# A change to a kernel

A Trainium2 kernel in Tile for eight cores. Each change is traced through the code before it is run; then its result is given, and at the end why.

## The inputs

From the reference program:

~~~python
kernel_name = 'mk_adaln_d1_jaxref_r8_23ed2e'
~~~

The reference program's inputs, by name, type and shape, before any split over the cores:

~~~text
L0_attn_x: bfloat16 [2, 1024, 256]
L0_attn_Wq: bfloat16 [256, 256]
L0_attn_Wk: bfloat16 [256, 256]
L0_attn_Wv: bfloat16 [256, 256]
L0_attn_Wo: bfloat16 [256, 256]
L0_attn_Wg1: bfloat16 [256, 16]
L0_attn_Wg2: bfloat16 [16, 256]
L0_attn_norm_weight: bfloat16 [256]
L0_ffn_gate_w: bfloat16 [16, 256]
L0_ffn_expert_gate_up: bfloat16 [16, 352, 256]
L0_ffn_expert_down: bfloat16 [16, 256, 176]
L0_ffn_shared_gate_up: bfloat16 [1408, 256]
L0_ffn_shared_down: bfloat16 [256, 704]
L0_ffn_shared_gate_vec: bfloat16 [1, 256]
L0_c: bfloat16 [2, 256]
L0_wmod: bfloat16 [256, 1536]
~~~

## The kernel

This version passes the check below.

~~~python
import ml_dtypes
import numpy as np
import concourse.bass as bass
from concourse import mybir
from concourse.libnrt import (
    TRN2_NUM_CORES_PER_NODE,
    PhysicalAddress,
    get_dma_mask_from_physical,
    logical_to_physical_core_id,
)
from concourse.kernels.custom_comms.operand import DstId, remote_transfer
BF = mybir.dt.bfloat16
F32 = mybir.dt.float32
ALU = mybir.AluOpType
ACT = mybir.ActivationFunctionType
AX = mybir.AxisListType
P = 128
ALL = ("core_a", "core_b", "hbm")
W = (1, 1, 3, 3, 8, 2)
def input_shard_spec():
    return {
        "L0_attn_x": ("core_a", ("core_b", "hbm"), None),
        "L0_c": ("core_a", None),
        "L0_ffn_expert_gate_up": (ALL, None, None),
        "L0_ffn_expert_down": (ALL, None, None),
        "L0_ffn_shared_gate_up": (ALL, None),
        "L0_ffn_shared_down": (None, ALL),
    }
def _tables():
    lam = -(2.0 ** (-8.0 * (np.arange(16, dtype=np.float64) + 1.0) / 16))
    theta = 10000.0 ** (-2.0 * np.arange(8, dtype=np.float64) / 16)
    per = np.zeros((8, P, 2834))
    rot = per[:, :, :2048].reshape(8, P, 2, 2, 512)
    i = np.arange(P)
    for r in range(8):
        for t in range(2):
            n = (r % 4) * 256 + t * 128 + i
            ang = (n[:, None].astype(np.float32) * theta[None].astype(np.float32)).astype(np.float64)
            c, s = np.cos(ang), np.sin(ang)
            cc = np.concatenate([c, c], 1)
            ss = np.concatenate([s, -s], 1)
            for side, sg in ((0, 1.0), (1, -1.0)):
                dec = np.exp(sg * lam[None, :] * (i[:, None] - 63.5))
                for k, tab in ((0, cc), (1, ss)):
                    rot[r, :, t, k, side * 256:(side + 1) * 256] = (dec[:, :, None] * tab[:, None, :]).reshape(P, 256)
    per[:, :, :2048] = rot.reshape(8, P, 2048)
    lam_hd = lam[np.arange(256) // 16]
    for r in range(8):
        b, j = divmod(r, 4)
        for i2 in range(j):
            s0 = (b * 4 + i2) * 16
            per[r, s0:s0 + 16, 2048:2304] = np.exp(lam_hd * (256.0 * (j - 1 - i2) + 64.5))[None]
    hd = np.arange(P) // 16
    bd = (hd[:, None] == hd[None, :]).astype(np.float64)
    tabs = []
    for pw in (0.0, 128.0, 191.5, 63.5):
        t = np.zeros((P, 2, P))
        for half in range(2):
            t[:, half, :] = bd * np.exp(lam[half * 8 + hd] * pw)[:, None]
        tabs.append(t.reshape(P, 256))
    causal = (np.arange(P)[:, None] <= np.arange(P)[None, :]).astype(np.float64)
    e16 = (np.arange(P)[:, None] % 16 == np.arange(P)[None, :] % 16).astype(np.float64)
    par = np.stack([(hd % 2 == 0), (hd % 2 == 1)], 1).astype(np.float64)
    sel = np.zeros((P, 3, P))
    for v in range(2):
        sel[2 * hd + v, v, np.arange(P)] = 1
    sel[16, 2, :] = 1
    per[:, :, 2304:] = np.concatenate([tabs[2], tabs[3], e16[:, 0:16], par], 1)[None]
    cst = np.concatenate([np.tile(causal, (1, 4)), tabs[0], tabs[1], e16, sel.reshape(P, 384)], 1)
    f = lambda a: np.ascontiguousarray(a).astype(ml_dtypes.bfloat16)
    return f(per), f(cst)
def kernel(tc, ins, outs):
    nc = tc.nc
    x_d, c_d = ins["L0_attn_x"], ins["L0_c"]
    out = outs[0]
    per_np, cst_np = _tables()
    per_d = nc.inline_tensor(per_np, name="per_tab")
    cst_d = nc.inline_tensor(cst_np, name="cst_tab")
    NCST = cst_np.shape[1]
    groups = [list(range(8))]
    ET = mybir.EngineType
    mm, tp = nc.tensor.matmul, nc.tensor.transpose
    V, S, G = nc.vector, nc.scalar, nc.gpsimd
    with (
        tc.sbuf_pool(name="cp", bufs=1) as cp,
        tc.sbuf_pool(name="wk", bufs=2) as wk,
        tc.sbuf_pool(name="sgp", bufs=4) as sgp,
        tc.psum_pool(name="ps", bufs=6) as ps,
        tc.psum_pool(name="pacc", bufs=2) as pacc,
        tc.manual_schedule(engines={ET.PE, ET.DVE, ET.Activation, ET.Pool}),
    ):
        def psum(shape, dt=F32, name="ps"):
            return ps.tile(shape, dt, name=name, tag="ps")
        junk = []
        def warm(n):
            for _ in range(n):
                mm(junk[-1][:, 0:256], lhsT=ident, rhs=wqk[:, 0, 0:256], start=True, stop=True, skip_group_check=True)
        sb = lambda shape, name, dt=BF: cp.tile(shape, dt, name=name)
        gun = sb([88, 10, 256], "gun")
        dn = sb([P, 2, 512], "dn")
        xs = sb([P, 2, 256], "xs")
        cst = sb([P, NCST], "cst")
        cT = sb([P, 2], "cT")
        wmod = sb([P, 2, 1536], "wmod")
        wqk = sb([P, 2, 512], "wqk")
        wv = sb([P, 2, 256], "wv")
        wo = sb([P, 2, 256], "wo")
        wg1 = sb([P, 2, 16], "wg1")
        wg2 = sb([16, 256], "wg2")
        nw = sb([P, 2], "nw")
        per = sb([P, 2834], "per")
        gwn = sb([17, 256], "gwn")
        dm = sb([P, 4], "dm", F32)
        dmo = sb([P, 8], "dmo", F32)
        ident_t = sb([P, P], "ident_t")
        oA = [sb([P, 8, 256], f"oA{t}") for t in range(2)]
        guT1 = sb([P, 16, 2, 22], "guT1")
        guT2 = sb([P, 16, 2, 22], "guT2")
        guT3 = sb([P, 32, 2, 6], "guT3")
        dT = sb([P, 4, 256], "dT")
        guA1 = sb([P, 8, 704], "guA1")
        guA2 = sb([P, 8, 704], "guA2")
        guA3 = sb([P, 8, 384], "guA3")
        dA = [sb([P, 8 * 256], f"dA{i}") for i in range(4)]
        eS = sb([16, 256], "eS")
        eA = sb([P, 256], "eA")
        V.memset(dm[:, 0:1], 0.0)
        V.memset(dm[:, 1:2], 1e-5)
        V.memset(dm[:, 2:3], 4e-6)
        zcol, eps5, eps6 = dm[:, 0:1], dm[:, 1:2], dm[:, 2:3]
        V.memset(dn[:, :, 176:192], 0.0)
        V.memset(dn[:, :, 456:512], 0.0)
        V.memset(oA[0][:], 0.0)
        V.memset(oA[1][:], 0.0)
        wm_d = ins["L0_wmod"].rearrange("(k p) n -> p k n", p=P)
        gu_d = ins["L0_ffn_expert_gate_up"].rearrange("e (t p) h -> e p t h", p=88)
        k_d = lambda n: ins[n].rearrange("(k p) n -> p k n", p=P)
        sy = nc.sync
        sy.dma_start(out=xs[:], in_=x_d[0].rearrange("(t p) h -> p t h", p=P))
        nc.scalar.dma_start(out=cT[:], in_=c_d[0].rearrange("(k p) -> p k", p=P))
        S.activation(out=dmo[:, 0:1], in_=zcol, func=ACT.Silu)
        G.memset(ident_t[:], 0.0)
        G.affine_select(out=ident_t[:], in_=ident_t[:], pattern=[[-1, P]], compare_op=ALU.not_equal, fill=1.0, base=0, channel_multiplier=1)
        ident = ident_t[:]
        sy.dma_start(out=wmod[:, :, 0:512], in_=wm_d[:, :, 0:512])
        sy.dma_start(out=gun[:, 0:4, :], in_=gu_d[0])
        sy.dma_start(out=wqk[:, :, 0:256], in_=k_d("L0_attn_Wq"))
        sy.dma_start(out=wqk[:, :, 256:512], in_=k_d("L0_attn_Wk"))
        pid = nc.gpsimd.partition_id()
        G.dma_start(out=per[:], in_=per_d[bass.ds(pid, 1), :, :].rearrange("o p n -> (o p) n"))
        sy.dma_start(out=wv[:], in_=k_d("L0_attn_Wv"))
        sy.dma_start(out=gun[:, 4:8, :], in_=gu_d[1])
        sy.dma_start(out=gun[:, 8:10, :], in_=ins["L0_ffn_shared_gate_up"].rearrange("(t p) h -> p t h", p=88))
        sy.dma_start(out=cst[:], in_=cst_d[:, :])
        sy.dma_start(out=wg1[:], in_=k_d("L0_attn_Wg1"))
        sy.dma_start(out=wg2[:], in_=ins["L0_attn_Wg2"][:, :])
        sy.dma_start(out=wmod[:, :, 512:1536], in_=wm_d[:, :, 512:1536])
        sy.dma_start(out=wo[:], in_=k_d("L0_attn_Wo"))
        sy.dma_start(out=nw[:], in_=ins["L0_attn_norm_weight"].rearrange("(k p) -> p k", p=P))
        ed = ins["L0_ffn_expert_down"].rearrange("e (k p) f -> e p k f", p=P)
        for e in range(2):
            sy.dma_start(out=dn[:, :, e * 192:e * 192 + 176], in_=ed[e])
        sy.dma_start(out=dn[:, :, 368:456], in_=ins["L0_ffn_shared_down"].rearrange("(k p) f -> p k f", p=P))
        sy.dma_start(out=gwn[0:16, :], in_=ins["L0_ffn_gate_w"][:, :])
        sy.dma_start(out=gwn[16:17, :], in_=ins["L0_ffn_shared_gate_vec"][:, :])
        rot = per[:, 0:2048].rearrange("p (t k n) -> p t k n", t=2, k=2)
        coef = per[:, 2048:2304]
        causal = cst[:, 0:512]
        tab = lambda ap: ap.rearrange("p (a b) -> p a b", a=2)
        bd0, bd128 = tab(cst[:, 512:768]), tab(cst[:, 768:1024])
        e16 = cst[:, 1024:1152]
        sel = cst[0:17, 1152:1536].rearrange("p (v m) -> p v m", v=3)
        bd191, bd63 = tab(per[:, 2304:2560]), tab(per[:, 2560:2816])
        sel16 = per[:, 2816:2832]
        par = per[:, 2832:2834]
        parF = sb([P, 2], "parF", F32)
        nwF = sb([P, 2], "nwF", F32)
        with tc.collective(
            replica_groups=groups,
            shared_outs=[eA[:], guA1[:], guA2[:], guA3[:]] + [d[:] for d in dA] + [o[:] for o in oA],
            sems=7,
        ) as cc:
            sc = sb([P, 2], "sc")
            S.activation(out=sc[:], in_=cT[:], func=ACT.Silu)
            modT = sb([P, 8], "modT", F32)
            def mod_mm(base_chunk):
                pm = psum([P, 4])
                for i in range(4):
                    col = base_chunk * 256 + i * 128
                    for k in range(2):
                        mm(pm[:, i:i + 1], lhsT=wmod[:, k, col:col + 128], rhs=sc[:, k:k + 1], start=(i == 0 and k == 0), stop=(i == 3 and k == 1))
                return pm
            def mod_evac(pm, dst):
                V.tensor_copy(out=modT[:, dst:dst + 2], in_=pm[:, 0:2])
                V.tensor_scalar(out=modT[:, dst + 2:dst + 4], in0=pm[:, 2:4], scalar1=1.0, scalar2=None, op0=ALU.add)
            st = sb([P, 4, 6], "st", F32)
            mv = sb([P, 4, 2], "mv", F32)
            rs = sb([P, 4], "rs", F32)
            xn = sb([P, 4, 256], "xn")
            for t in range(2):
                V.bn_stats(out=st[:, t, :], in_=xs[:, t, :])
            for t in range(2):
                V.bn_aggr(out=mv[:, t, :], in_=st[:, t, :])
            S.activation(out=rs[:, 0:2], in_=mv[:, 0:2, 1], func=ACT.Abs_reciprocal_sqrt, bias=eps5)
            S.activation(out=dmo[:, 1:2], in_=rs[:, 0:1], func=ACT.Silu)
            mod_evac(mod_mm(0), 0)
            for t in range(2):
                V.tensor_scalar(out=xn[:, t, :], in0=xs[:, t, :], scalar1=mv[:, t, 0:1], scalar2=rs[:, t:t + 1], op0=ALU.subtract, op1=ALU.mult)
            def gu_tp(e, k):
                pw = psum([P, 352], BF)
                for i in range(4):
                    tp(pw[:, 88 * i:88 * i + 88], gun[:, 4 * e + i, k * 128:(k + 1) * 128], ident[0:88, 0:88])
                return pw
            def gu_evac(eng, pw, dst, k):
                o_ = dst[:, :, k, :].rearrange("p i (w j) -> p w i j", w=2)
                i_ = pw[:].rearrange("p (w j i) -> p w i j", w=2, i=16)
                if eng is S:
                    S.copy(out=o_, in_=i_)
                else:
                    V.tensor_copy(out=o_, in_=i_)
            pw00 = gu_tp(0, 0)
            hT = sb([P, 2, 256], "hT")
            px = [psum([P, 256], BF) for k in range(2)]
            for t in range(2):
                for k in range(2):
                    tp(px[k][:, t * 128:(t + 1) * 128], xn[:, t, k * 128:(k + 1) * 128], ident)
            V.tensor_scalar(out=hT[:, 0, :], in0=px[0][:], scalar1=modT[:, 2:3], scalar2=modT[:, 0:1], op0=ALU.mult, op1=ALU.add)
            S.activation(out=hT[:, 1, :], in_=px[1][:], func=ACT.Identity, scale=modT[:, 3:4], bias=modT[:, 1:2])
            gu_evac(S, pw00, guT1, 0)
            pw01 = gu_tp(0, 1)
            gu_evac(V, pw01, guT1, 1)
            rq = sb([P, 2, 512], "rq")
            vS = sb([P, 2, 256], "vS")
            a = lambda ap: ap.rearrange("p (h s d) -> p h s d", s=2, d=8)
            pqk = []
            for t in range(2):
                pqk.append(psum([P, 512]))
                for k in range(2):
                    mm(pqk[t][:], lhsT=hT[:, k, t * 128:(t + 1) * 128], rhs=wqk[:, k, :], start=(k == 0), stop=(k == 1))
            scb = sb([P, 2, P], "scb")
            V.tensor_copy(out=scb[:], in_=sc[:].unsqueeze(2).to_broadcast([P, 2, P]))
            pv = psum([P, 2, 256])
            for t in range(2):
                for k in range(2):
                    mm(pv[:, t, :], lhsT=hT[:, k, t * 128:(t + 1) * 128], rhs=wv[:, k, :], start=(t == 0 and k == 0), stop=(t == 1 and k == 1))
            sl = []
            for t in range(2):
                sl.append(wk.tile([P, 512], BF, name="sl"))
                S.activation(out=sl[t][:], in_=pqk[t][:], func=ACT.Silu)
            S.copy(out=vS[:], in_=pv[:])
            V.tensor_copy(out=parF[:], in_=par)
            po = [pacc.tile([P, 256], F32, name=f"po{t}", tag="acc") for t in range(2)]
            junk.append(po[0])
            warm(W[0])
            def rotate(t):
                t1 = wk.tile([P, 512], BF, name="t1")
                t2 = wk.tile([P, 512], BF, name="t2")
                V.tensor_tensor(out=t2[:], in0=sl[t][:], in1=rot[:, t, 1, :], op=ALU.mult)
                V.tensor_tensor(out=t1[:], in0=sl[t][:], in1=rot[:, t, 0, :], op=ALU.mult)
                for s_ in range(2):
                    V.tensor_tensor(out=a(rq[:, t, :])[:, :, s_, :], in0=a(t1[:])[:, :, s_, :], in1=a(t2[:])[:, :, 1 - s_, :], op=ALU.add)
            qT = sb([P, 2, 2, P], "qT")
            kT = sb([P, 2, 2, P], "kT")
            qB = sb([P, 2, 2, 2, P], "qB")
            te = [sb([P, 2, P], f"te{t}") for t in range(2)]
            def qk_tp(t):
                pq, pk = psum([P, 2, P], BF), psum([P, 2, P], BF)
                for i in range(2):
                    tp(pq[:, i, :], rq[:, t, i * 128:(i + 1) * 128], ident)
                for i in range(2):
                    tp(pk[:, i, :], rq[:, t, 256 + i * 128:256 + (i + 1) * 128], ident)
                return pq, pk
            def state_mm(t):
                pst = psum([P, 2, P])
                for half in range(2):
                    mm(pst[:, half, :], lhsT=vS[:, t, half * 128:(half + 1) * 128], rhs=rq[:, t, 256 + half * 128:256 + (half + 1) * 128], start=(half == 0), stop=(half == 1))
                return pst
            def make_qB(t):
                for pr in range(2):
                    V.tensor_scalar(out=qB[:, t, :, pr, :], in0=qT[:, t], scalar1=parF[:, pr:pr + 1], scalar2=None, op0=ALU.mult)
            rotate(0)
            pq0, pk0 = qk_tp(0)
            pst0 = state_mm(0)
            S.copy(out=qT[:, 0], in_=pq0[:])
            S.copy(out=kT[:, 0], in_=pk0[:])
            warm(W[1])
            rotate(1)
            pst1 = state_mm(1)
            pq1, pk1 = qk_tp(1)
            make_qB(0)
            V.tensor_tensor(out=te[0][:], in0=pst0[:], in1=bd191, op=ALU.mult)
            V.tensor_tensor(out=te[1][:], in0=pst1[:], in1=bd63, op=ALU.mult)
            S.copy(out=qT[:, 1], in_=pq1[:])
            S.copy(out=kT[:, 1], in_=pk1[:])
            def bcast(dst, src, sem, pattern="R p f -> S p R f"):
                return cc.remote_dma_broadcast_einops(dst, src, remote_sem=cc.sems[sem], repeat=pattern)
            def gather_gu(dst, src, sem):
                inc = bcast(dst[:], src[:].rearrange("p a k b -> p (a k b)"), sem)
                cc.wait_inc(cc.sems[sem], inc, acquire=[dst[:]])
            sM = [[sb([P, 512], f"sM{t}{q}") for q in range(4)] for t in range(2)]
            pss = {}
            def scores(t):
                for half in range(2):
                    for quad in range(4):
                        if half == 0:
                            pss[t, quad] = psum([P, 512])
                        sl_ = slice(quad * 32, quad * 32 + 32)
                        mm(pss[t, quad][:, half * 256:(half + 1) * 256], lhsT=kT[sl_, t, half, :], rhs=qB[sl_, t, half, :, :].rearrange("p a b -> p (a b)"), start=(half == 0), stop=(half == 1))
            def mask(t, quad):
                if quad in (0, 2):
                    raw = wk.tile([P, 512], BF, name="raw", bufs=4)
                    S.copy(out=raw[:], in_=pss[t, quad][:])
                    G.affine_select(out=sM[t][quad][:].rearrange("p (a b) -> p a b", a=4), in_=raw[:].rearrange("p (a b) -> p a b", a=4), pattern=[[0, 4], [1, 128]], compare_op=ALU.is_ge, fill=0.0, base=0, channel_multiplier=-1)
                else:
                    V.tensor_tensor(out=sM[t][quad][:], in0=pss[t, quad][:], in1=causal, op=ALU.mult)
            def intra(t):
                first = [True]
                for quad in (1, 0, 3, 2):
                    for half in range(2):
                        for pr in range(2):
                            h = half * 8 + quad * 2 + pr
                            o0 = (half * 2 + pr) * 128
                            mm(po[t][:, h * 16:(h + 1) * 16], lhsT=sM[t][quad][:, o0:o0 + 128], rhs=vS[:, t, h * 16:(h + 1) * 16], start=first[0], stop=False, skip_group_check=True)
                            first[0] = False
            def gate_mm(chunk):
                pg_ = psum([P, 256])
                for k in range(2):
                    mm(pg_[:], lhsT=scb[:, k, :], rhs=wmod[:, k, chunk * 256:(chunk + 1) * 256], start=(k == 0), stop=(k == 1))
                return pg_
            scores(0)
            pe = psum([16, 256])
            for t in range(2):
                mm(pe[:], lhsT=sel16, rhs=te[t][:].rearrange("p a b -> p (a b)"), start=(t == 0), stop=(t == 1))
            S.copy(out=eS[:], in_=pe[:])
            inc = cc.remote_dma_broadcast_einops(eA[:], eS[:], remote_sem=cc.sems[0], repeat="R p f -> S (R p) f")
            cc.wait_inc(cc.sems[0], inc, acquire=[eA[:]])
            gather_gu(guA1, guT1, 1)
            mask(0, 1)
            mask(0, 0)
            make_qB(1)
            mask(0, 3)
            mask(0, 2)
            warm(W[2])
            scores(1)
            pga = gate_mm(2)
            gas = sb([P, 256], "gas", F32)
            gaa = sb([P, 256], "gaa", F32)
            ga = sb([P, 256], "ga", F32)
            for quad in (1, 0, 3, 2):
                mask(1, quad)
            pg1 = psum([16, 256])
            for k in range(2):
                mm(pg1[:], lhsT=wg1[:, k, :], rhs=hT[:, k, :], start=(k == 0), stop=(k == 1))
            g1T = sb([16, 256], "g1T")
            S.copy(out=g1T[:], in_=pg1[:])
            ps0 = psum([P, 2, P])
            for half in range(2):
                mm(ps0[:, half, :], lhsT=rq[:, 0, 256 + half * 128:256 + (half + 1) * 128], rhs=vS[:, 0, half * 128:(half + 1) * 128], start=(half == 0), stop=(half == 1))
            b1 = sb([P, 2, P], "b1")
            V.tensor_tensor(out=b1[:], in0=ps0[:], in1=bd128, op=ALU.mult)
            pw10 = gu_tp(1, 0)
            pg = psum([P, 2, 256])
            for t in range(2):
                mm(pg[:, t, :], lhsT=g1T[:, t * 128:(t + 1) * 128], rhs=wg2[:], start=(t == 0), stop=(t == 1))
            th = sb([P, 2, 256], "th", F32)
            gu_evac(S, pw10, guT2, 0)
            pw11 = gu_tp(1, 1)
            S.activation(out=th[:], in_=pg[:], func=ACT.Tanh, scale=0.5)
            gu_evac(S, pw11, guT2, 1)
            gather_gu(guA2, guT2, 2)
            S.activation(out=dmo[:, 2:3], in_=th[:, 0, 0:1], func=ACT.Abs_reciprocal_sqrt, bias=eps5)
            intra(0)
            eC = sb([P, 256], "eC")
            V.tensor_tensor(out=eC[:], in0=eA[:], in1=coef, op=ALU.mult)
            pu = psum([P, 2, P])
            for half in range(2):
                mm(pu[:, half, :], lhsT=eC[:, half * 128:(half + 1) * 128], rhs=e16, start=(half == 0), stop=(half == 1))
            intra(1)
            for half in range(2):
                mm(po[1][:, half * 128:(half + 1) * 128], lhsT=qT[:, 1, half, :], rhs=b1[:, half, :], start=False, stop=False, skip_group_check=True)
            V.tensor_scalar(out=gas[:], in0=pga[:], scalar1=0.0, scalar2=-0.5, op0=ALU.is_ge, op1=ALU.add)
            for t, tb in ((0, bd0), (1, bd128)):
                u = sb([P, 2, P], f"u{t}")
                V.tensor_tensor(out=u[:], in0=pu[:], in1=tb, op=ALU.mult)
                for half in range(2):
                    mm(po[t][:, half * 128:(half + 1) * 128], lhsT=qT[:, t, half, :], rhs=u[:, half, :], start=False, stop=(half == 1), skip_group_check=True)
            G.tensor_copy(out=nwF[:], in_=nw[:])
            pm3 = mod_mm(3)
            pgw = psum([P, 2, 32], BF)
            for k in range(2):
                tp(pgw[:, k, 0:17], gwn[:, k * 128:(k + 1) * 128], ident[0:17, 0:17])
            gwT = sb([P, 2, 32], "gwT")
            wos = sb([P, 2, 256], "wos")
            V.scalar_tensor_tensor(out=gaa[:], in0=gas[:], scalar=4.0, in1=pga[:], op0=ALU.mult, op1=ALU.mult)
            pd = [psum([P, 2, 256], BF) for _ in range(2)]
            for t in range(4):
                for k in range(2):
                    tp(pd[t // 2][:, t % 2, k * 128:(k + 1) * 128], dn[:, k, t * 128:(t + 1) * 128], ident)
            S.copy(out=dT[:, 0:2, :], in_=pd[0][:])
            zn = sb([P, 2, 256], "zn")
            oT = sb([P, 2, 2, P], "oT")
            x1 = sb([P, 2, 256], "x1", F32)
            h2T = sb([P, 2, 256], "h2T")
            ms = sb([P, 2, 16], "ms", F32)
            z = [sb([P, 256], f"z{t}", F32) for t in range(2)]
            zq = [sb([P, 256], f"zq{t}", F32) for t in range(2)]
            g16 = lambda ap: ap.rearrange("p (h d) -> p h d", d=16)
            for t in range(2):
                V.scalar_tensor_tensor(out=z[t][:], in0=th[:, t, :], scalar=1.0, in1=po[t][:], op0=ALU.add, op1=ALU.mult)
                S.activation(out=zq[t][:], in_=z[t][:], func=ACT.Square)
            V.scalar_tensor_tensor(out=ga[:], in0=gaa[:], scalar=0.5, in1=gas[:], op0=ALU.max, op1=ALU.mult)
            mod_evac(pm3, 4)
            V.tensor_copy(out=gwT[:, :, 0:17], in_=pgw[:, :, 0:17])
            S.copy(out=dT[:, 2:4, :], in_=pd[1][:])
            pw3 = psum([P, 2, 2, 96], BF)
            V.memset(pw3[:].rearrange("p a b c -> p (a b c)").bitcast(F32).rearrange("p (a c) -> p a c", c=48)[:, :, 44:48], 0.0)
            for k in range(2):
                for i in range(2):
                    tp(pw3[:, k, i, 0:88], gun[:, 8 + i, k * 128:(k + 1) * 128], ident[0:88, 0:88])
            pgb = gate_mm(5)
            py = [pacc.tile([P, 256], F32, name=f"py{t}", tag="acc") for t in range(2)]
            junk.append(py[1])
            warm(W[3])
            for t in range(2):
                V.tensor_reduce(out=ms[:, t, :], in_=g16(zq[t][:]), axis=AX.X, op=ALU.add)
                S.activation(out=ms[:, t, :], in_=ms[:, t, :], func=ACT.Abs_reciprocal_sqrt, scale=1.0 / 16, bias=eps6)
            wos_k = lambda k: V.scalar_tensor_tensor(out=wos[:, k, :], in0=wo[:, k, :], scalar=nwF[:, k:k + 1], in1=ga[:], op0=ALU.mult, op1=ALU.mult)
            for t in range(2):
                V.tensor_tensor(out=g16(zn[:, t, :]), in0=g16(z[t][:]), in1=ms[:, t, :].unsqueeze(2).to_broadcast([P, 16, 16]), op=ALU.mult)
                pz = psum([P, 2, P], BF)
                for k in range(2):
                    tp(pz[:, k, :], zn[:, t, k * 128:(k + 1) * 128], ident)
                S.copy(out=oT[:, t], in_=pz[:])
            for k in range(2):
                wos_k(k)
            for u in range(2):
                S.copy(out=guT3[:, 16 * u:16 * u + 16].rearrange("p i k j -> p k i j"), in_=pw3[:, :, u, :].rearrange("p k (j i) -> p k i j", i=16))
            gather_gu(guA3, guT3, 3)
            gr = sb([P, 256], "gr", F32)
            gs = sb([P, 256], "gs", F32)
            gb_t = sb([P, 256], "gb", F32)
            gb = gb_t[:]
            S.copy(out=gr[:], in_=pgb[:])
            for i in range(4):
                inc = cc.remote_dma_broadcast_einops(
                    dA[i][:], dT[:, i, :], remote_sem=cc.sems[4], repeat="R (j i) h -> S (R i) (j h)", sizes={"i": 16})
            cc.wait_inc(cc.sems[4], 4 * inc, acquire=[d[:] for d in dA])
            G.tensor_scalar(out=gs[:], in0=gr[:], scalar1=0.0, scalar2=-0.5, op0=ALU.is_ge, op1=ALU.add)
            G.tensor_tensor(out=gr[:], in0=gs[:], in1=gr[:], op=ALU.mult)
            G.tensor_scalar(out=gr[:], in0=gr[:], scalar1=0.125, scalar2=4.0, op0=ALU.max, op1=ALU.mult)
            G.tensor_tensor(out=gb, in0=gr[:], in1=gs[:], op=ALU.mult)
            for t in range(2):
                pa = psum([P, 256])
                for k in range(2):
                    mm(pa[:], lhsT=oT[:, t, k, :], rhs=wos[:, k, :], start=(k == 0), stop=(k == 1))
                V.tensor_tensor(out=x1[:, t, :], in0=pa[:], in1=xs[:, t, :], op=ALU.add)
            warm(W[4])
            for t in range(2):
                V.bn_stats(out=st[:, 2 + t, :], in_=x1[:, t, :])
            for t in range(2):
                V.bn_aggr(out=mv[:, 2 + t, :], in_=st[:, 2 + t, :])
                S.activation(out=rs[:, 2 + t:3 + t], in_=mv[:, 2 + t, 1:2], func=ACT.Abs_reciprocal_sqrt, bias=eps5)
            S.activation(out=dmo[:, 3:4], in_=rs[:, 3:4], func=ACT.Silu)
            for t in range(2):
                V.tensor_scalar(out=xn[:, 2 + t, :], in0=x1[:, t, :], scalar1=mv[:, 2 + t, 0:1], scalar2=rs[:, 2 + t:3 + t], op0=ALU.subtract, op1=ALU.mult)
            for t in range(2):
                pt = psum([P, 2, P], BF)
                for k in range(2):
                    tp(pt[:, k, :], xn[:, 2 + t, k * 128:(k + 1) * 128], ident)
                for k in range(2):
                    V.tensor_scalar(out=h2T[:, k, t * 128:(t + 1) * 128], in0=pt[:, k, :], scalar1=modT[:, 6 + k:7 + k], scalar2=modT[:, 4 + k:5 + k], op0=ALU.mult, op1=ALU.add)
            warm(W[5])
            f1, f2, f3 = (g[:].rearrange("p r f -> p (r f)") for g in (guA1, guA2, guA3))
            def tiles_of(kind, j):
                def ap(which, k):
                    if kind < 2:
                        c0 = k * 22 + which * 11 + j
                        return (f1, f2)[kind][:, bass.ds(c0, 128, step=44)]
                    c0 = which * 1536 + k * 6 + j
                    return f3[:, bass.ds(c0, 128, step=12)]
                return ap, (0, 12, 23)[kind] + j
            order = [(0, j) for j in range(10)] + [(1, j) for j in range(10)] + [(0, 10), (1, 10)] + [(2, j) for j in range(6)]
            NP = len(order) // 2
            hm = [sb([P, 2, 256], f"hm{p}") for p in range(NP)]
            gup = {}
            cwT = sb([17, 256], "cwT")
            cwb = sb([P, 3, 256], "cwb")
            def gate_up(p):
                pg_ = psum([P, 2, 256])
                pu_ = psum([P, 2, 256])
                for which, pt_ in ((0, pg_), (1, pu_)):
                    for i in range(2):
                        ap, _ = tiles_of(*order[2 * p + i])
                        for k in range(2):
                            mm(pt_[:, i, :], lhsT=ap(which, k), rhs=h2T[:, k, :], start=(i == 0 and k == 0), stop=(i == 1 and k == 1), skip_group_check=True)
                sg = sgp.tile([P, 2, 256], BF, name="sg")
                S.activation(out=sg[:], in_=pg_[:], func=ACT.Silu)
                gup[p] = (sg, pu_)
            def up(p):
                sg, pu_ = gup[p]
                V.tensor_tensor(out=hm[p][:], in0=pu_[:], in1=sg[:], op=ALU.mult)
            def weigh(p):
                v = [order[2 * p + i][0] for i in range(2)]
                in1 = cwb[:, 0:2, :] if v == [0, 1] else cwb[:, v[0]:v[0] + 1, :].to_broadcast([P, 2, 256])
                V.tensor_tensor(out=hm[p][:], in0=hm[p][:], in1=in1, op=ALU.mult)
            def down(t, p):
                for i in range(2):
                    jd = tiles_of(*order[2 * p + i])[1]
                    mm(py[t][:], lhsT=hm[p][:, i, t * 128:(t + 1) * 128], rhs=dA[jd // 8][:, (jd % 8) * 256:(jd % 8 + 1) * 256], start=(p == 0 and i == 0), stop=(p == NP - 1 and i == 1))
            pl = psum([P, 2, 32])
            for t in range(2):
                for k in range(2):
                    mm(pl[:, t, 0:17], lhsT=h2T[:, k, t * 128:(t + 1) * 128], rhs=gwT[:, k, 0:17], start=(t == 0 and k == 0), stop=(t == 1 and k == 1))
            lg = sb([P, 2, 17], "lg", F32)
            top = sb([P, 2, 8], "top", F32)
            rep = sb([P, 2, 16], "rep", F32)
            dl = sb([P, 2, 17], "dl", F32)
            tl = sb([P, 2, 17], "tl", F32)
            den = sb([P, 2, 16], "den", F32)
            ee = sb([P, 2, 16], "ee", F32)
            sm = sb([P, 2], "sm", F32)
            cw = sb([P, 2, 17], "cw")
            V.tensor_copy(out=lg[:], in_=pl[:, :, 0:17])
            for t in range(2):
                V.max(out=top[:, t, :], in_=lg[:, t, 0:16])
            V.tensor_copy(out=dl[:, :, 16:17], in_=lg[:, :, 16:17])
            V.tensor_tensor(out=dl[:, :, 0:16], in0=lg[:, :, 0:16], in1=top[:, :, 0:1].to_broadcast([P, 2, 16]), op=ALU.subtract)
            S.activation(out=tl[:], in_=dl[:], func=ACT.Tanh, scale=0.5)
            V.memset(top[:, :, 4:8], 3.0e38)
            for t in range(2):
                V.match_replace(out=rep[:, t, :], in_to_replace=top[:, t, :], in_values=lg[:, t, 0:16], imm_value=-3.0e38)
            V.tensor_scalar(out=den[:], in0=tl[:, :, 0:16], scalar1=-1.0, scalar2=1.0, op0=ALU.mult, op1=ALU.add)
            V.tensor_tensor(out=rep[:], in0=rep[:], in1=lg[:, :, 0:16], op=ALU.not_equal)
            V.reciprocal(out=den[:], in_=den[:])
            V.tensor_scalar(out=cw[:, :, 16:17], in0=tl[:, :, 16:17], scalar1=0.5, scalar2=0.5, op0=ALU.mult, op1=ALU.add)
            V.scalar_tensor_tensor(out=ee[:], in0=tl[:, :, 0:16], scalar=1.0, in1=den[:], op0=ALU.add, op1=ALU.mult)
            V.tensor_tensor(out=ee[:], in0=ee[:], in1=rep[:], op=ALU.mult)
            V.tensor_reduce(out=sm[:], in_=ee[:], axis=AX.X, op=ALU.add)
            V.reciprocal(out=sm[:], in_=sm[:])
            V.tensor_tensor(out=cw[:, :, 0:16], in0=ee[:], in1=sm[:].unsqueeze(2).to_broadcast([P, 2, 16]), op=ALU.mult)
            for p in range(3):
                gate_up(p)
            up(0)
            pcw = psum([17, 256], BF)
            for t in range(2):
                tp(pcw[:, t * 128:(t + 1) * 128], cw[:, t, :], ident)
            V.tensor_copy(out=cwT[:], in_=pcw[:])
            up(1)
            gate_up(3)
            pb = psum([P, 2, 256])
            for v in range(2):
                mm(pb[:, v, :], lhsT=sel[:, v, :], rhs=cwT[:], start=(v == 0), stop=(v == 1))
            S.copy(out=cwb[:, 0:2, :], in_=pb[:])
            up(2)
            up(3)
            gate_up(4)
            pb2 = psum([P, 256])
            mm(pb2[:], lhsT=sel[:, 2, :], rhs=cwT[:], start=True, stop=True)
            S.copy(out=cwb[:, 2, :], in_=pb2[:])
            weigh(0)
            weigh(1)
            up(4)
            weigh(2)
            weigh(3)
            LAG = 4
            for p in range(5, NP):
                gate_up(p)
                down(0, p - LAG - 1)
                up(p)
                weigh(p - 1)
            weigh(NP - 1)
            for p in range(NP - LAG - 1, NP - 1):
                down(0, p)
            down(1, 0)
            down(0, NP - 1)
            for p in range(1, NP):
                down(1, p)
            ys = sb([P, 2, 256], "ys", F32)
            of = [sb([P, 256], f"of{t}") for t in range(2)]
            for t in range(2):
                V.tensor_tensor(out=ys[:, t, :], in0=py[t][:], in1=gb, op=ALU.mult)
                V.tensor_tensor(out=of[t][:], in0=ys[:, t, :], in1=x1[:, t, :], op=ALU.add)
            for arm in tc.SwitchCoreId([ET.Pool], n=2 * TRN2_NUM_CORES_PER_NODE):
                rank = arm.logical % 8
                root = logical_to_physical_core_id(arm.logical - rank, arm.node_id_4, trn_type="TRN2")
                pa_ = PhysicalAddress.from_phys(root)
                legal = get_dma_mask_from_physical(arm.pa.phys, root)
                mask_ = 0
                for e in [e for e in range(16) if legal >> e & 1][:8]:
                    mask_ |= 1 << e
                for t in range(2):
                    cc.remote_dma_fused([remote_transfer(
                        dst_ids=[DstId(rid=pa_.rid, pnc=pa_.pnc)],
                        dma_engine_mask=mask_,
                        remote_sem=cc.sems[5 + t].sem,
                        src=of[t][:],
                        dst=oA[t][:, rank, :],
                    )])
                if rank == 0:
                    for t in range(2):
                        cc.wait_inc(cc.sems[5 + t], 64, acquire=[oA[t][:]])
        ov = out.rearrange("b (j t p) h -> t p (b j) h", t=2, p=P)
        for t in range(2):
            nc.sync.dma_start(out=ov[t], in_=oA[t][:])
~~~

## The check

Each version is built for the chip and then run in the instruction-level simulator with its race detector on. The run must end, and the outputs must be finite and agree with the reference within bounds. A version can fail by a data race, a semaphore race, a deadlock, NaN or inf, wrong values, a read of memory that it has not written, or a refusal by the build. The simulator fills memory that was never written with NaN and refuses most reads of bytes that still belong to an earlier tile. Tile gives a tile its slot at its first write; tiles of one tag take their slots in the order in which the code first writes them, while other ready work may be reordered; a deadlock over slots is found when the kernel is built.

## Change 1, to the kernel above

~~~diff
--- before.py
+++ after.py
@@ -445,10 +445,6 @@
                 inc = cc.remote_dma_broadcast_einops(
                     dA[i][:], dT[:, i, :], remote_sem=cc.sems[4], repeat="R (j i) h -> S (R i) (j h)", sizes={"i": 16})
             cc.wait_inc(cc.sems[4], 4 * inc, acquire=[d[:] for d in dA])
-            G.tensor_scalar(out=gs[:], in0=gr[:], scalar1=0.0, scalar2=-0.5, op0=ALU.is_ge, op1=ALU.add)
-            G.tensor_tensor(out=gr[:], in0=gs[:], in1=gr[:], op=ALU.mult)
-            G.tensor_scalar(out=gr[:], in0=gr[:], scalar1=0.125, scalar2=4.0, op0=ALU.max, op1=ALU.mult)
-            G.tensor_tensor(out=gb, in0=gr[:], in1=gs[:], op=ALU.mult)
             for t in range(2):
                 pa = psum([P, 256])
                 for k in range(2):
@@ -459,7 +455,7 @@
                 V.bn_stats(out=st[:, 2 + t, :], in_=x1[:, t, :])
             for t in range(2):
                 V.bn_aggr(out=mv[:, 2 + t, :], in_=st[:, 2 + t, :])
-                S.activation(out=rs[:, 2 + t:3 + t], in_=mv[:, 2 + t, 1:2], func=ACT.Abs_reciprocal_sqrt, bias=eps5)
+                G.tensor_scalar(out=rs[:, 2 + t:3 + t], in0=mv[:, 2 + t, 1:2], scalar1=1e-5, scalar2=-0.5, op0=ALU.add, op1=ALU.pow)
             S.activation(out=dmo[:, 3:4], in_=rs[:, 3:4], func=ACT.Silu)
             for t in range(2):
                 V.tensor_scalar(out=xn[:, 2 + t, :], in0=x1[:, t, :], scalar1=mv[:, 2 + t, 0:1], scalar2=rs[:, 2 + t:3 + t], op0=ALU.subtract, op1=ALU.mult)
@@ -575,6 +571,10 @@
             down(0, NP - 1)
             for p in range(1, NP):
                 down(1, p)
+            G.tensor_scalar(out=gs[:], in0=gr[:], scalar1=0.0, scalar2=-0.5, op0=ALU.is_ge, op1=ALU.add)
+            G.tensor_tensor(out=gr[:], in0=gs[:], in1=gr[:], op=ALU.mult)
+            G.tensor_scalar(out=gr[:], in0=gr[:], scalar1=0.125, scalar2=4.0, op0=ALU.max, op1=ALU.mult)
+            G.tensor_tensor(out=gb, in0=gr[:], in1=gs[:], op=ALU.mult)
             ys = sb([P, 2, 256], "ys", F32)
             of = [sb([P, 256], f"of{t}") for t in range(2)]
             for t in range(2):
~~~

### Trace

1. Hunks, in the diff's order.
 - Hunk 1 removes four Pool instructions that build `gb` from `gr` through `gs`. They stood just after `cc.wait_inc(cc.sems[4], 4 * inc, ...)`.
 - Hunk 2 replaces the ScalarE `Abs_reciprocal_sqrt` that writes `rs[:, 2 + t:3 + t]` with a Pool `tensor_scalar` (add 1e-5, then pow -0.5). The operands are `mv` and `rs`, both F32 in SBUF.
 - Hunk 3 puts the four removed instructions after the last `down(1, p)`, before `ys`.
 - No PSUM tag, semaphore, tile shape or `sb` allocation changes.

2. Who writes and reads the gate chain? `S.copy(out=gr[:], in_=pgb[:])` still precedes the sends of `dT`. `pgb` is released at that copy as before, so the six slots of tag "ps" see no change.
 - Between the old and new places, does any line read `gb`, `gs` or `gr`? `gate_up`, `up`, `weigh`, `down`, the router lines and the `x1` lines name none of them.
 - The first reader of `gb` is `V.tensor_tensor(out=ys[:, t, :], in0=py[t][:], in1=gb, ...)`, which comes after hunk 3.
 - The writes therefore still precede the read in the traced order, and the wait from Pool to VectorE is derived from it.

3. Are the four moved lines themselves unchanged? Line 1 writes `gs` = ±0.5. Line 2 sets `gr` = |gr|/2. Line 3 sets `gr` = max(gr·0.125, 4.0) as written, by the unchanged operator order `op0=ALU.max, op1=ALU.mult`: max(gr, 0.125)·4. Line 4 gives `gb`.
 - For gr = 1 this is 0.5, 2.0, 1.0; for gr = -0.1 it is 0.05, 0.5, -0.25.
 - Each operand keeps its partitions, so of what Pool wrote, Q7 core k reads only what core k wrote. The Trainium skill's GPSIMD page warns about reads of another core's partitions; none occurs here.

4. Is the new Pool instruction legal in its operands? `mv[:, 2 + t, 1:2]` is a [128, 1] F32 slice of SBUF and `rs[:, 2 + t:3 + t]` is the same shape; Pool touches no PSUM here. Both scalars are immediates.
 - Is `pow` accepted on Pool? The Trainium skill does not say. The operand sides close; this opcode point stays as a remaining risk.

5. Does it compute the same quantity? The old line gave 1/sqrt(|var + 1e-5|) with `bias=eps5`, where `eps5` was set by `V.memset(dm[:, 1:2], 1e-5)`. The new line gives (var + 1e-5)^-0.5.
 - The variance from `bn_aggr` is non-negative, so the base is at least about 1e-5 and the result at most about 316. At var = 1 it is about 1.0. No zero or negative base reaches pow, so no NaN follows.
 - `eps5` still has readers earlier; nothing dangles.

6. Order around `rs`, t = 0: VectorE `bn_aggr` writes `mv[:, 2, :]`, Pool reads `mv[:, 2, 1:2]` and writes `rs[:, 2:3]`. For t = 1 the columns are `mv[:, 3, :]` and `rs[:, 3:4]`.
 - The readers are `S.activation(out=dmo[:, 3:4], in_=rs[:, 3:4], ...)` and the two `xn[:, 2 + t, :]` lines on VectorE. All follow in the code, and all are ordinary tile accesses, so the cross-engine waits are derived.
 - Columns 0:2 of `rs`, written by ScalarE earlier, are disjoint from the new writes.

7. Can the Pool queue close a cycle? Pool order is now: sends on `sems[4]`, the wait if it sits on Pool, pow(0), pow(1), the four gate lines, then the `SwitchCoreId` arms.
 - Suppose the `sems[4]` wait blocks Pool. Every core's four sends stand before its own wait and read `dT`, whose writers `S.copy(out=dT[:, 0:2, :], ...)` and `S.copy(out=dT[:, 2:4, :], ...)` stand earlier and need no `rs`. All cores reach their sends, so the wait ends.
 - pow(t) needs `bn_aggr`, which needs `x1`, hence `pa`, `oT` and `wos`. `wos` needs `nwF`, written by `G.tensor_copy(out=nwF[:], ...)`, ahead in Pool order. No edge returns to a later Pool line.

8. Can the late gate lines stall the end? They need only `gr`. VectorE's `ys` waits for `gb`, and the arms wait for `of`, which VectorE writes after `ys`. The direction is Pool gate, VectorE, Pool send: acyclic. `wait_inc(cc.sems[5 + t], 64, ...)` and its eight senders are untouched.

9. ScalarE neighbours: with the two activations gone, `Square` and `Abs_reciprocal_sqrt` on `ms` are followed by copies and the Silu into `dmo[:, 3:4]`. The Trainium skill says the compiler back end places a table load before an activation that needs one, so removal costs no correctness.

10. Weighing: data flow, ordering and values all close. The riskiest new access is the Pool write of `rs[:, 2 + t:3 + t]`, closed by the `xn` lines that read it later as an ordinary dependency. What remains is acceptance of `pow` on Pool, a build refusal if it failed; nothing printed points to that. The forecast is a pass.

Verdict before the run: it passes the check (chance of passing: 83 in 100).

### Result

The version was refused by the build.

~~~text
AssertionError: tensor_scalar on nc.gpsimd: op0=add and op1=pow must each be one of bypass, add, subtract, mult, max, min, is_equal, is_gt, is_ge, is_le, is_lt, the Pool engine's TENSOR_SCALAR op set (neuron-cc: NCC_IXCG966 "Instruction engine check failed (Pool)"; a bit-vector op pair is a Vector-engine-only form there, NCC_IBIR766). not_equal and the bit-vector ops run on nc.vector.tensor_scalar; divide, pow, mod and abs_max on neither engine's tensor_scalar
~~~

## Why change 1 failed

Another version passed the same check. Against the failing version:

~~~diff
--- before.py
+++ after.py
@@ -127,6 +127,7 @@
         V.memset(dm[:, 0:1], 0.0)
         V.memset(dm[:, 1:2], 1e-5)
         V.memset(dm[:, 2:3], 4e-6)
+        V.memset(dm[:, 3:4], -0.5)
         zcol, eps5, eps6 = dm[:, 0:1], dm[:, 1:2], dm[:, 2:3]
         V.memset(dn[:, :, 176:192], 0.0)
         V.memset(dn[:, :, 456:512], 0.0)
@@ -455,7 +456,8 @@
                 V.bn_stats(out=st[:, 2 + t, :], in_=x1[:, t, :])
             for t in range(2):
                 V.bn_aggr(out=mv[:, 2 + t, :], in_=st[:, 2 + t, :])
-                G.tensor_scalar(out=rs[:, 2 + t:3 + t], in0=mv[:, 2 + t, 1:2], scalar1=1e-5, scalar2=-0.5, op0=ALU.add, op1=ALU.pow)
+                G.tensor_scalar(out=rs[:, 2 + t:3 + t], in0=mv[:, 2 + t, 1:2], scalar1=1e-5, scalar2=None, op0=ALU.add)
+                G.tensor_tensor(out=rs[:, 2 + t:3 + t], in0=rs[:, 2+t:3+t], in1=dm[:, 3:4], op=ALU.pow)
             S.activation(out=dmo[:, 3:4], in_=rs[:, 3:4], func=ACT.Silu)
             for t in range(2):
                 V.tensor_scalar(out=xn[:, 2 + t, :], in0=x1[:, t, :], scalar1=mv[:, 2 + t, 0:1], scalar2=rs[:, 2 + t:3 + t], op0=ALU.subtract, op1=ALU.mult)
~~~

The added line `G.tensor_scalar(out=rs[:, 2 + t:3 + t], in0=mv[:, 2 + t, 1:2], scalar1=1e-5, scalar2=-0.5, op0=ALU.add, op1=ALU.pow)` issues a fused add-then-pow on Pool. The message gives the deciding rule: on `nc.gpsimd` a `tensor_scalar` takes, for `op0` and `op1`, only bypass, add, subtract, mult, max, min, is_equal, is_gt, is_ge, is_le and is_lt. `add` is in that set and `pow` is not, so the assertion fires while the kernel is being built, before any value or order matters. The message adds that `pow` runs on neither engine's `tensor_scalar`. The rule comes from the message.

The moved gate chain uses only `is_ge`, `add`, `mult` and `max` in its two `tensor_scalar` lines, all inside the set, so it has no part in the refusal.

Hunk 2 of the repair removes the fault: `tensor_scalar` keeps only the add (`scalar2=None`), and the power moves to `G.tensor_tensor(..., in1=dm[:, 3:4], op=ALU.pow)`, which the passing build accepted. Hunk 1 supplies that exponent with `V.memset(dm[:, 3:4], -0.5)`; column 3 of `dm` was not written before. This cures the refusal by using another instruction form; it does not merely silence a check.

On a chip. The build refuses this version, so no program exists and nothing reaches a chip.

The trace in hindsight. Step 4 went wrong. It asked "Is `pow` accepted on Pool?", answered "The Trainium skill does not say", and left the point "as a remaining risk". Step 10 then said "nothing printed points to that" and forecast a pass. The forecast took it as likely that Pool's `tensor_scalar` accepts `pow`, with nothing to support that. The printed code gave a warning: every other Pool `tensor_scalar` uses only `is_ge`, `add`, `max` and `mult`, and no other line uses `pow` on any engine, while the replaced line took the reciprocal root on ScalarE with `Abs_reciprocal_sqrt`. That is a sign, not proof; someone who knew the op set would have had the refusal from `op1=ALU.pow` alone.

Step 9 lists `Square` and `Abs_reciprocal_sqrt` on `ms` as "followed by copies and the Silu"; that holds for the listed lines. Step 3 also misstates line 3 at first: max(gr·0.125, 4.0) is not what `op0=ALU.max, op1=ALU.mult` computes; the form that follows it, max(gr, 0.125)·4, is right, and the sample values use that one. Those sample values and the ordering in steps 2, 6, 7 and 8 recount correctly, but bear on a program that was never built.

To carry over. When a change moves a ScalarE function onto a Pool `tensor_scalar`, check each of `op0` and `op1` against that engine's op set for that instruction form; `pow` is refused there, though the passing build took it in a Pool `tensor_tensor`.
